# A change to a kernel

A Trainium2 kernel in Tile. Each change is traced through the code before it is run; then its result is given, and at the end why.

## The inputs

From the reference program:

~~~python
kernel_name = 'mk_seq_postln_d1_jaxref_r4_a786d5'
_drawn_inputs = setup_inputs
def setup_inputs(seed: int=0):
    np.random.seed(seed)
    _w = jnp.asarray
    def _L0_attn_setup():
        import jax, jax.numpy as jnp
        import numpy as np
        B, N, E, H = (2, 512, 256, 16)
        D = E // H
        LN_EPS = 1e-05
        key = jax.random.key(seed)
        k1, k2 = jax.random.split(key)
        x = jax.random.normal(k1, (B, N, E), dtype=jnp.float32)
        gamma = jnp.ones((E,), dtype=jnp.float32)
        beta = jnp.zeros((E,), dtype=jnp.float32)
        w_qkv = jax.random.normal(k2, (3 * E, E), dtype=jnp.float32) * E ** (-0.5)
        return {'x': x, 'gamma': gamma, 'beta': beta, 'w_qkv': w_qkv}
    _L0_attn_in = _L0_attn_setup()
    def _L0_ffn_setup():
        import jax, jax.numpy as jnp
        import numpy as np
        D_IN, D_HID = (256, 1024)
        def _ternary(key, shape):
            return jax.random.randint(key, shape, -1, 2).astype(jnp.float32)
        def _tlin(x, w, s):
            return jnp.einsum('bsi,oi->bso', x, w) * s
        key = jax.random.key(seed)
        ks = jax.random.split(key, 12)
        inv = lambda fan: 1.0 / np.sqrt(fan).astype(np.float32)
        return {'x': jax.random.normal(ks[0], (4, 512, D_IN), dtype=jnp.float32), 'w1_w': _ternary(ks[1], (D_HID, D_IN)), 'w1_s': jax.random.uniform(ks[2], (D_HID,), dtype=jnp.float32) * inv(D_IN), 'w2_w': _ternary(ks[3], (D_HID, D_IN)), 'w2_s': jax.random.uniform(ks[4], (D_HID,), dtype=jnp.float32) * inv(D_IN), 'h1_w': _ternary(ks[5], (D_HID, D_HID)), 'h1_s': jax.random.uniform(ks[6], (D_HID,), dtype=jnp.float32) * inv(D_HID), 'h2_w': _ternary(ks[7], (D_HID, D_HID)), 'h2_s': jax.random.uniform(ks[8], (D_HID,), dtype=jnp.float32) * inv(D_HID), 'w3_w': _ternary(ks[9], (D_IN, D_HID)), 'w3_s': jax.random.uniform(ks[10], (D_IN,), dtype=jnp.float32) * inv(D_HID)}
    _L0_ffn_in = _L0_ffn_setup()
    _d = {'L0_attn_x': _L0_attn_in['x'], 'L0_attn_gamma': _L0_attn_in['gamma'], 'L0_attn_beta': _L0_attn_in['beta'], 'L0_attn_w_qkv': _L0_attn_in['w_qkv'], 'L0_ffn_w1_w': _L0_ffn_in['w1_w'], 'L0_ffn_w1_s': _L0_ffn_in['w1_s'], 'L0_ffn_w2_w': _L0_ffn_in['w2_w'], 'L0_ffn_w2_s': _L0_ffn_in['w2_s'], 'L0_ffn_h1_w': _L0_ffn_in['h1_w'], 'L0_ffn_h1_s': _L0_ffn_in['h1_s'], 'L0_ffn_h2_w': _L0_ffn_in['h2_w'], 'L0_ffn_h2_s': _L0_ffn_in['h2_s'], 'L0_ffn_w3_w': _L0_ffn_in['w3_w'], 'L0_ffn_w3_s': _L0_ffn_in['w3_s']}
    _x0 = _d['L0_attn_x']
    _d['L0_attn_x'] = jax.random.normal(jax.random.fold_in(jax.random.key(seed), 1), (1, 4096, 256), dtype=_x0.dtype)
    del _x0
    return _d
def setup_inputs(seed=0):
    import zlib
    import numpy as np
    out = dict(_drawn_inputs(seed))
    spreads = {'L0_attn_gamma': (1.0, 0.2), 'L0_attn_beta': (0.0, 0.1)}
    factors = {'L0_ffn_w1_w': 8.0,
     'L0_ffn_w1_s': 8.0,
     'L0_ffn_w2_w': 8.0,
     'L0_ffn_w2_s': 8.0,
     'L0_ffn_h1_w': 8.0,
     'L0_ffn_h1_s': 8.0,
     'L0_ffn_h2_w': 8.0,
     'L0_ffn_h2_s': 8.0,
     'L0_ffn_w3_w': 8.0,
     'L0_ffn_w3_s': 8.0}
    for name, (base, spread) in spreads.items():
        noise = np.random.default_rng([zlib.crc32(name.encode()), seed]).standard_normal(out[name].shape)
        drawn = base * np.exp(spread * noise) if base else spread * noise
        out[name] = jnp.asarray(drawn.astype(out[name].dtype))
    for name, factor in factors.items():
        out[name] = (out[name] * factor).astype(out[name].dtype)
    return out
~~~

## The kernel

This version passes the check below. Parts that the changes do not touch are left out, as marked.

~~~python
from contextlib import ExitStack, contextmanager
import concourse.bass as bass
import concourse.tile as tile
from concourse import mybir
from concourse.masks import make_identity
F32 = mybir.dt.float32
FR = mybir.dt.float32r
AF = mybir.ActivationFunctionType
ALU = mybir.AluOpType
AX = mybir.AxisListType
PSUM = bass.MemoryType.PSUM
DRAM = bass.MemoryType.DRAM
N, E, H, D = 4096, 256, 16, 16
HID = 1024
HALF = 512
# ... lines 16 to 21 stand in the diff
QB = 4
EXTRA = 5.0
HOLD = 5
# ... lines 25 to 32 stand in the diff
TRANSPOSE = 0.14
BLOCK = 84.0
NEG = -3e38
WEIGHTS = (("w1T", 2, HID), ("w2T", 2, HID), ("h1T", 8, HID), ("h2T", 8, HID), ("w3T", 8, E))
def tokens(ap):
    return ap.rearrange("(t p) e -> p t e", p=P)
class Layer:
    def __init__(self, tc, a):
        self.tc, self.nc, self.a = tc, tc.nc, a
        self.last = {}
    def pool(self, ctx, name, bufs=1, **kw):
        return ctx.enter_context(self.tc.tile_pool(name=name, bufs=bufs, reuse_waits="tile", **kw))
    def after(self, inst, name):
        self.tc.add_manual_dep(
            inst, name, mybir.DependencyInfo(mybir.DependencyClass.NoSync, mybir.DependencyReason.DATA),
            reason="in order",
        )
    @contextmanager
    def in_order(self, *engines):
        block = self.nc.cur_bb.bb
        start = len(block.instructions)
        yield
        last = {}
        for i in block.instructions[start:]:
            if i.engine in engines:
                if i.engine in last:
                    self.after(i, last[i.engine])
                last[i.engine] = i.name
    def chain(self, key):
        inst = self.nc.cur_bb.bb.instructions[-1]
# ... lines 63 to 68 stand in the diff
            dram = self.pool(ctx, "dram", space=DRAM)
            cst = self.pool(ctx, "cst")
            self.small = self.pool(ctx, "small", 4)
            self.qaug = [dram.tile([H, 48, B], F32, name=f"qaug{b}") for b in range(NB)]
            self.kaug = [dram.tile([H, KR, B], F32, name=f"kaug{b}") for b in range(NB)]
            self.vaug = [dram.tile([NQ, P, 4, 4, D + 1], F32, name=f"vaug{b}") for b in range(NB)]
            self.attn = [dram.tile([B, E], F32, name=f"attn{b}") for b in range(NB)]
            self.ident = cst.tile([P, P], F32, name="ident")
            make_identity(nc, self.ident)
            self.mhalf = cst.tile([P, 4], F32, name="mhalf")
            nc.gpsimd.memset(self.mhalf, -0.5)
            self.wbad = cst.tile([P, 22], F32, name="wbad")
            self.wseq = (
                [("glu", g, 0) for g in range(4)]
                + [(n, g, k) for n in ("h1T", "h2T") for g in range(4) for k in range(2)]
                + [("w3T", 0, k) for k in range(2)]
            )
            self.sc = {}
            for n in ("w1_s", "w2_s", "h1_s", "h2_s"):
                self.sc[n] = cst.tile([P, 8], F32, name=n)
            self.w1_half = cst.tile([P, 8], F32, name="w1_half")
            self.s3 = cst.tile([P, E], F32, name="s3")
            with ExitStack() as fctx, self.in_order(mybir.EngineType.PE):
                self.layer(fctx)
            bad = self.verdict(cst)
            with tc.If(bad > 0), ExitStack() as gctx:
                self.general(gctx)
    def scales(self):
        for n, t in self.sc.items():
            self.nc.sync.dma_start(t, self.a[n].rearrange("(c p) -> p c", p=P))
        self.nc.gpsimd.tensor_scalar(self.w1_half, self.sc["w1_s"], 0.5, None, ALU.mult)
        s3 = self.a["w3_s"].rearrange("(o f) -> o f", o=1)
        self.nc.sync.dma_start(self.s3, s3.broadcast_to([P, E]))
    def layernorm(self, dst, src):
        nc, small = self.nc, self.small
        mv = small.tile([P, 4, 2], F32, name="mv")
        for t in range(4):
            st = small.tile([P, 6], F32, name="st")
            nc.vector.bn_stats(st, src[:, t])
            nc.vector.bn_aggr(mv[:, t], st)
        ve = small.tile([P, 4], F32, name="ve")
        nc.gpsimd.tensor_scalar(ve, mv[:, :, 1], EPS, None, ALU.add)
        rs = small.tile([P, 4], F32, name="rs")
        nc.gpsimd.tensor_tensor(rs, ve, self.mhalf, ALU.pow)
        mr = small.tile([P, 4], F32, name="mr")
        nc.vector.scalar_tensor_tensor(mr, mv[:, :, 0], -1.0, rs, ALU.mult, ALU.mult)
# ... lines 115 to 121 stand in the diff
            xb = wk.tile([P, 4, E], F32, name="xb")
            nc.sync.dma_start(xb, tokens(a["x"][b * B : (b + 1) * B]))
            self.layernorm(xb, xb)
            return xb
# ... lines 126 to 132 stand in the diff
                    xn[:, c], tp, AF.Identity, bias=bet[:, c : c + 1], scale=gam[:, c : c + 1]
                )
                yield 4 * TRANSPOSE, True
            xh = wk.tile([P, 2, B], FR, name="xh")
            nc.vector.tensor_copy(xh, xn)
            xl = wk.tile([P, 2, B], FR, name="xl")
            nc.vector.tensor_tensor(xl, xn, xh.bitcast(F32), ALU.subtract)
            parts[b] = xh, xl
        w = one.tile([P, 2, 3 * E], F32, name="wqkv")
# ... lines 142 to 146 left out
        parts = {}
        with self.tc.high_priority():
            xb = norm(0)
            yield from front(0, xb)
        xb = norm(1)
        wh = one.tile([P, 2, 3 * E], FR, name="wh")
        nc.vector.tensor_copy(wh, w)
        wl = one.tile([P, 2, 3 * E], FR, name="wl")
# ... lines 155 to 157 left out
        vst = [one.tile([P, NQ, 4, 4, D + 1], F32, name=f"vst{i}") for i in range(2)]
        for v in vst:
            nc.gpsimd.memset(v, 1.0)
        for b in range(NB):
# ... lines 162 to 173 stand in the diff
                nc.vector.tensor_tensor(kl, kp, kh.bitcast(F32), ALU.subtract)
                for g, i in enumerate(order):
                    for T in range(2):
# ... lines 177 to 183 stand in the diff
                        yield from front(b + 1, xb)
# ... lines 185 to 203 stand in the diff
        ctx = actx
        one = self.pool(ctx, "a1")
        small = self.pool(ctx, "as", 3)
        mk = self.pool(ctx, "mk", 2)
        sk = self.pool(ctx, "sk", 2)
# ... lines 209 to 215 stand in the diff
        self.tail = False
        self.ahead = 0.0
        finished = set()
        queue = list(ORDER[:-1])
        slots = [None] * SLOTS
        turn = 0
        project = self.projections(pctx)
        def piece():
            nonlocal project, turn
            if project:
                for x in project:
                    return x
                project = None
                pctx.close()
                self.feed_pools(fctx)
            for _ in range(SLOTS):
                if not slots[turn] and queue and queue[0] in finished:
                    slots[turn] = self.feed(queue.pop(0), turn)
                if slots[turn]:
# ... lines 235 to 261 stand in the diff
        tri = one.tile([P, P], FR, name="tri")
        nc.vector.tensor_copy(tri, tri_f)
        opsum = ps.tile([P, B], F32, name="opsum")
        nc.vector.memset(opsum, 0.0)
        self.scales()
        steps = [(qb, qd) for qb in ORDER for qd in range(NQ)]
        order = {
            "m": [(qb, qd, kb) for qb, qd in steps for kb in range(qb + 1)],
            "s": [(qb, qd, kb) for qb, qd in steps for kb in [qb] + list(range(qb))],
        }
        loaded, tiles = {"m": 0, "s": 0}, {}
        def fetch(kind, key):
            seq = order[kind]
            j = seq.index(key)
            while loaded[kind] < min(j + 2, len(seq)) and seq[loaded[kind]][2] <= self.projected:
                qb, qd, kb = nxt = seq[loaded[kind]]
                kt = (mk if kind == "m" else sk).tile([P, 2, B], FR, name=kind + "k")
# ... lines 279 to 285 stand in the diff
                    vt = sk.tile([P, 4, 4, D + 1], F32, name="vk")
                    nc.sync.dma_start(
                        vt.rearrange("p t h d -> p (t h d)"), self.vaug[kb][qd].rearrange("p t h d -> p (t h d)")
                    )
                tiles[kind, nxt] = kt, vt
                loaded[kind] += 1
# ... lines 292 to 302 stand in the diff
            for kb in range(qb + 1):
                kt, _ = fetch("m", (qb, qd, kb))
# ... lines 305 to 366 stand in the diff
            for j in range(4):
                nc.tensor.matmul(
                    opsum[32 * j : 32 * j + D + 1, lo:], vt[:, t, j], pt[j // 2][:, j % 2, lo:],
                    start=first, stop=last,
                )
            if not last:
                return
# ... lines 374 to 380 stand in the diff
                rl = small.tile([P, 4, 4], F32, name="rl")
                nc.vector.reciprocal(rl, trv[:, :, :, D])
                ao = wk.tile([P, 4, 4, D], F32, name="ao")
                nc.vector.tensor_tensor(ao, trv[:, :, :, 0:D], rl.unsqueeze(3).to_broadcast([P, 4, 4, D]), ALU.mult)
                nc.sync.dma_start(
                    tokens(self.attn[qb][:, qd * 64 : (qd + 1) * 64]), ao.rearrange("p t j d -> p t (j d)")
# ... lines 387 to 412 stand in the diff
                extra = min(EXTRA, 0.8 * size[i])
                lead = size[i] + extra
                yield False
# ... lines 416 to 483 stand in the diff
        for _ in self.feed(ORDER[-1], 0):
            pass
    def feed_pools(self, ctx):
        self.fw = [self.pool(ctx, f"fw{i}", 3, side="right") for i in range(SLOTS)]
        self.fa = self.pool(ctx, "fa", 4, side="right")
        self.fk = self.pool(ctx, "fk", side="right")
        self.ft = self.pool(ctx, "ft", 2, side="right")
        self.wtiles = [[], []]
    def weights(self, slot, n):
        while len(self.wtiles[slot]) < min(n, len(self.wseq)):
            wt = self.fw[slot].tile([P, 4, 256], FR, name="wt")
            for dst, src in self.sources(len(self.wtiles[slot]), wt):
                self.nc.gpsimd.dma_start(dst, src)
            self.wtiles[slot].append(wt)
        return self.wtiles[slot]
    def start(self, b, slot):
        nc, fk = self.nc, self.fk
        x1 = fk.tile([P, 4, E], F32, name=f"x1{slot}")
        nc.sync.dma_start(x1, tokens(self.a["x"][b * B : (b + 1) * B]))
        at = fk.tile([P, 4, E], F32, name="at")
        nc.sync.dma_start(at, tokens(self.attn[b]))
        nc.gpsimd.tensor_tensor(at, x1, at, ALU.add)
        self.layernorm(x1, at)
        return x1
    def sources(self, j, wt):
        n, g, k = self.wseq[j]
        cols = slice(256 * g, 256 * (g + 1))
        view = lambda name: self.a[name].rearrange("(k p) c -> p k c", p=P)
        if n == "glu":
            return [(wt[:, 2 * i : 2 * i + 2], view(("w1T", "w2T")[i])[:, :, cols]) for i in range(2)]
        return [(wt, view(n)[:, 4 * k : 4 * k + 4, cols])]
    def inspect(self, j, wt):
        nc = self.nc
        raw = self.traw.tile([P, 4, 256], F32, name="raw")
        for dst, src in self.sources(j, raw):
            nc.sync.dma_start(dst, src)
        nc.vector.scalar_tensor_tensor(
            raw, raw, 1.0, wt.bitcast(F32), ALU.mult, ALU.not_equal, accum_out=self.wbad[:, j : j + 1]
        )
# ... lines 523 to 532 stand in the diff
        def pause(n):
            until = self.clock + n
            while self.clock < until and not self.tail:
                yield None, True
        def split(src, hi, lo):
            eng = nc.vector if self.tail else nc.gpsimd
            eng.tensor_copy(hi, src)
            eng.tensor_tensor(lo, src, hi.bitcast(F32), ALU.subtract)
        def pair(pool=None):
# ... lines 542 to 611 stand in the diff
                    self.chain("table")
                self.hold = HOLD
                self.ahead += HOLD / 2
                h = [pair(), pair()]
# ... lines 616 to 639 stand in the diff
        nc.gpsimd.tensor_tensor(ys, ys, x1, ALU.add)
        self.layernorm(ys, ys)
        nc.sync.dma_start(tokens(a["out"][b * B : (b + 1) * B]), ys)
    def general(self, ctx):
        nc, a, sc = self.nc, self.a, self.sc
        fk = self.fk = self.pool(ctx, "fkg")
        fw = self.pool(ctx, "fwg")
        hp = self.pool(ctx, "hpg", 16)
        tmp = self.pool(ctx, "tmpg", 3)
        ps = self.pool(ctx, "fpsg", 8, space=PSUM)
        w = []
        for name, kc, cols in WEIGHTS:
            w.append(fw.tile([P, kc, cols], F32, name=name))
            nc.sync.dma_start(w[-1], a[name].rearrange("(k p) c -> p k c", p=P))
        w1, w2, h1, h2, w3 = w
        bank = lambda: ps.tile([P, B], F32, name="bank")
        def product(wt, c, parts):
            out = bank()
            for k, v in enumerate(parts):
                nc.tensor.matmul(out, wt[:, k, c * P : (c + 1) * P], v, start=k == 0, stop=k == len(parts) - 1)
            return out
        for b in range(NB):
            x1 = self.start(b, 0)
            xt = fk.tile([P, 2, B], F32, name="xt")
            for c in range(2):
                tp = bank()
# ... lines 666 to 670 left out
            for c in range(8):
# ... lines 672 to 674 left out
                h.append(hp.tile([P, B], F32, name="h"))
                nc.vector.scalar_tensor_tensor(h[-1], s2, sc["w2_s"][:, c : c + 1], g, ALU.mult, ALU.mult)
            for wt, sn in ((h1, "h1_s"), (h2, "h2_s")):
                parts, h = h, []
                for c in range(8):
                    s = product(wt, c, parts)
                    h.append(hp.tile([P, B], F32, name="h"))
                    nc.scalar.activation(h[-1], s, AF.Gelu, scale=sc[sn][:, c : c + 1])
            ys = fk.tile([P, 4, E], F32, name="ys")
            for u in range(2):
                yp = bank().rearrange("p (t e) -> p t e", e=E)
# ... lines 686 to 695 left out
    def verdict(self, cst):
        nc = self.nc
        with ExitStack() as ctx:
            ps = self.pool(ctx, "vps", space=PSUM)
            bad = cst.tile([P, 1], F32, name="bad")
            nc.vector.tensor_reduce(bad, self.wbad, AX.X, ALU.add)
            one = cst.tile([P, 1], F32, name="one")
# ... lines 703 to 710 left out
def kernel(**inputs):
# ... lines 712 to 727 left out
    aps = {
        k[:-3]: nc.dram_tensor(k, v.shape, mybir.dt.from_np(v.dtype), kind="ExternalInput").ap()
        for k, v in arrays.items()
    }
    aps["out"] = nc.dram_tensor("out", (N, E), F32, kind="ExternalOutput").ap()
# ... lines 733 to 736 left out
~~~

## The check

Each version is built for the chip and then run in the instruction-level simulator with its race detector on. The run must end, and the outputs must be finite and agree with the reference within bounds. A version can fail by a data race, a semaphore race, a deadlock, NaN or inf, wrong values, a read of memory that it has not written, or a refusal by the build. The simulator fills memory that was never written with NaN and refuses most reads of bytes that still belong to an earlier tile. Tile gives a tile its slot at its first write; tiles of one tag take their slots in the order in which the code first writes them, while other ready work may be reordered; a deadlock over slots is found when the kernel is built. The race detector takes semaphore waits and drains, with what follows from them, as order. Queue order serves between TensorE's matmuls and transposes, except in the row-tile case below; on another engine it does not order a compute instruction's write after an earlier compute instruction's read, whatever the distance. It also counts as data races, when nothing orders them, two engines on one PSUM bank and 32-partition quadrant, reads included; two matmuls from different row tiles of one tiling mode into one bank and quadrant; and two Pool instructions in which different Q7 cores both read or both write the same 16 partitions, the cores being counted from each operand's start partition. A wait on an engine's compute instruction covers its earlier compute instructions. Most reads of SBUF or PSUM bytes last written under another tensor's name are refused, padding included.

## Change 1, to the kernel above

~~~diff
--- before.py
+++ after.py
@@ -16,6 +16,7 @@
 EPS = 1e-5
 P = 128
 B = 512
+KH = P // 2
 NB = N // B
 NQ = H // 4
 KR = 50
@@ -25,8 +26,9 @@
 BACK = 0.06
 PB = 7
 SLOTS = 2
-ROW = 3
-EARLY = 2.0
+LAG = 3
+MOST = 4
+SLACK = 2.0
 ORDER = (0, 1, 3, 4, 5, 6, 7, 2)
 FIRST = 2
 MM = 0.233
@@ -63,6 +65,38 @@
         if key in self.last:
             self.after(inst, self.last[key])
         self.last[key] = inst.name
+    def duo(self):
+        return self.ps.tile([P, 2, B], F32, name="f", tag="f", bufs=4 if self.plain else 1)
+    def single(self):
+        if self.plain:
+            return self.duo()[:, 0]
+        return self.ps.tile([P, B], F32, name="s", tag="s", bufs=5)
+    def free(self):
+        while self.clock < self.taken and not self.plain:
+            yield None, True
+    def products2(self, outs, ops, cost):
+        n = len(ops[0])
+        if self.plain:
+            for out, op in zip(outs, ops):
+                for j, (w, x) in enumerate(op):
+                    self.nc.tensor.matmul(out, w, x, start=j == 0, stop=j == n - 1)
+                    if j % 8 == 7 or j == n - 1:
+                        yield cost * (j % 8 + 1), j == n - 1
+            return
+        for turn in range(2):
+            self.midway = turn == 1
+            while turn and not self.apart:
+                yield None, True
+            for j in range(n):
+                for e in range(2):
+                    rows = slice(P // 2 * e, P // 2 * (e + 1))
+                    w, x = ops[e ^ turn][j]
+                    self.nc.tensor.matmul(
+                        outs[e ^ turn], w[rows], x[rows], start=turn == j == 0, stop=turn == 1 and j == n - 1
+                    )
+                self.apart = False
+                self.midway = turn == 0 or j < n - 1
+                yield cost, j == n - 1
     def run(self):
         tc, nc, a = self.tc, self.nc, self.a
         with ExitStack() as ctx:
@@ -115,7 +149,7 @@
         for t in range(4):
             nc.scalar.activation(dst[:, t], src[:, t], AF.Identity, bias=mr[:, t : t + 1], scale=rs[:, t : t + 1])
     def projections(self, ctx):
-        nc, a, ps = self.nc, self.a, self.ps
+        nc, a = self.nc, self.a
         one = self.pool(ctx, "p1", side="right")
         wk = self.pool(ctx, "pw", 2, side="right")
         def norm(b):
@@ -126,7 +160,7 @@
         def front(b, xb):
             xn = wk.tile([P, 2, B], F32, name="xn", bufs=1)
             for c in range(2):
-                tp = ps.tile([P, B], F32, name="m", tag="m")
+                tp = self.single()
                 for t in range(4):
                     nc.tensor.transpose(tp[:, t * P : (t + 1) * P], xb[:, t, c * P : (c + 1) * P], self.ident)
                 nc.scalar.activation(
@@ -162,12 +196,14 @@
             xh, xl = parts.pop(b)
             prods = [(wh, xh, c) for c in range(2)] + [(wl, xh, c) for c in range(2)] + [(wh, xl, c) for c in range(2)]
             for off, dst, order in ((E, self.kaug, (0, 0, 1)), (0, self.qaug, (0, 1, 0))):
-                kp = ps.tile([P, 2, B], F32, name="s", tag="s", bufs=3)
-                for T in range(2):
-                    for n, (wp, xp, c) in enumerate(prods):
-                        nc.tensor.matmul(
-                            kp[:, T], wp[:, c, off + T * P : off + (T + 1) * P], xp[:, c], start=n == 0, stop=n == 5
-                        )
+                yield from self.free()
+                kp = self.duo()
+                yield from self.products2(
+                    [kp[:, T] for T in range(2)],
+                    [[(wp[:, c, off + T * P : off + (T + 1) * P], xp[:, c]) for wp, xp, c in prods] for T in range(2)],
+                    MM,
+                )
+                self.taken = self.clock + 4
                 kh = wk.tile([P, 2, B], FR, name="kh")
                 nc.scalar.copy(kh, kp)
                 kl = wk.tile([P, 2, B], FR, name="kl")
@@ -177,7 +213,6 @@
                         (nc.scalar if b == 0 and i == 0 else nc.sync).dma_start(
                             dst[b][8 * T : 8 * T + 8, 16 * g : 16 * g + 16, :], (kh, kl)[i][:, T].bitcast(F32)
                         )
-                yield 12 * MM, True
                 if dst is self.kaug:
                     nc.sync.dma_start(self.kaug[b][:, 48:KR, :], ones)
                     if b + 1 < NB:
@@ -185,19 +220,23 @@
                         if b + 2 < NB:
                             xb = norm(b + 2)
             v = vst[b % 2]
-            vps = ps.tile([P, 4, E], F32, name="s", tag="s", bufs=3)
-            for t in range(4):
-                for n, (wp, xp, c) in enumerate(prods):
-                    nc.tensor.matmul(
-                        vps[:, t], xp[:, c, t * P : (t + 1) * P], wp[:, c, 2 * E :], start=n == 0, stop=n == 5
-                    )
+            yield from self.free()
+            vps = self.duo().rearrange("p u (t e) -> p (u t) e", e=E)
+            for t in range(2):
+                yield from self.products2(
+                    [vps[:, u] for u in (t, t + 2)],
+                    [[(xp[:, c, u * P : (u + 1) * P], wp[:, c, 2 * E :]) for wp, xp, c in prods] for u in (t, t + 2)],
+                    MM / 2,
+                )
+            self.taken = self.clock + 3
             for t in range(4):
                 nc.scalar.copy(v[:, :, t, :, 0:D], vps[:, t].rearrange("p (q h d) -> p q h d", q=NQ, d=D))
             nc.sync.dma_start(
                 self.vaug[b].rearrange("q p t h d -> p q (t h d)"), v.rearrange("p q t h d -> p q (t h d)")
             )
             self.projected = b
-            yield 12 * MM, True
+            if self.plain:
+                yield 0.0, True
     def layer(self, ctx):
         nc = self.nc
         actx, pctx, fctx = ExitStack(), ExitStack(), ctx
@@ -209,7 +248,11 @@
         qp = self.pool(ctx, "qp", QB)
         pp = self.pool(ctx, "pp", PB)
         wk = self.pool(ctx, "aw", 2)
-        ps = self.ps = self.pool(ctx, "aps", space=PSUM)
+        sctx = ExitStack()
+        self.ps = self.pool(sctx, "sps", space=PSUM)
+        self.plain = self.apart = True
+        self.midway = False
+        self.taken = 0
         self.projected = -1
         self.clock = 0
         self.hold = 0
@@ -235,27 +278,29 @@
                     x = next(slots[turn], None)
                     if x is None:
                         slots[turn] = None
-                    elif x[0] is not None:
+                    elif x[0] is not None or self.midway:
                         return x
                 turn = (turn + 1) % SLOTS
             return None, True
         while self.projected < FIRST - 1:
             piece()
-        half = P // 2
+        sctx.close()
+        ps = self.ps = self.pool(ctx, "aps", space=PSUM)
+        self.plain = False
         pick_f = wk.tile([P, 2, P], F32, name="ao")
         nc.gpsimd.memset(pick_f, 0.0)
         tri_f = wk.tile([P, P], F32, name="ao")
         nc.gpsimd.memset(tri_f, NEG)
         for e in range(2):
-            rows = slice(half * e, half * (e + 1))
+            rows = slice(KH * e, KH * (e + 1))
             for i in range(2):
                 nc.vector.tensor_copy(
-                    pick_f[rows, i, half * i : half * (i + 1)], self.ident[rows, half * e : half * (e + 1)]
+                    pick_f[rows, i, KH * i : KH * (i + 1)], self.ident[rows, KH * e : KH * (e + 1)]
                 )
-            nc.gpsimd.memset(tri_f[rows, 0:half], 0.0)
+            nc.gpsimd.memset(tri_f[rows, 0:KH], 0.0)
             nc.gpsimd.affine_select(
-                out=tri_f[rows, 0:half], in_=tri_f[rows, 0:half], compare_op=ALU.is_ge, fill=NEG, base=0,
-                pattern=[[-1, half]], channel_multiplier=1,
+                out=tri_f[rows, 0:KH], in_=tri_f[rows, 0:KH], compare_op=ALU.is_ge, fill=NEG, base=0,
+                pattern=[[-1, KH]], channel_multiplier=1,
             )
         pick = one.tile([P, 2, P], FR, name="pick")
         nc.vector.tensor_copy(pick, pick_f)
@@ -279,7 +324,7 @@
                 for e in range(2):
                     hs = slice(4 * qd + e, 4 * qd + 4, 2)
                     nc.sync.dma_start(
-                        kt[half * e : half * e + KR].bitcast(F32), self.kaug[kb][hs].rearrange("r p t -> p r t")
+                        kt[KH * e : KH * e + KR].bitcast(F32), self.kaug[kb][hs].rearrange("r p t -> p r t")
                     )
                 vt = None
                 if kind == "s":
@@ -292,11 +337,12 @@
             return tiles[kind, key]
         qtile = {}
         def row_max(qb, qd):
+            nonlocal wa
             qt = qtile[qb, qd] = qp.tile([P, 2, B], FR, name="qt")
             for e in range(2):
                 hs = slice(4 * qd + e, 4 * qd + 4, 2)
                 nc.sync.dma_start(
-                    qt[half * e : half * e + 48].bitcast(F32), self.qaug[qb][hs].rearrange("r p t -> p r t")
+                    qt[KH * e : KH * e + 48].bitcast(F32), self.qaug[qb][hs].rearrange("r p t -> p r t")
                 )
             mp = small.tile([P, 2, 2, 4, NB], F32, name="mp")
             nc.gpsimd.memset(mp, NEG)
@@ -305,62 +351,62 @@
                 for t in range(4):
                     k1 = (t + 1) * P if kb == qb else B
                     for r in range(2):
-                        m = ps.tile([P, 2, B], F32, name="s", tag="s", bufs=3)
-                        for e in range(2):
-                            rows = slice(half * e, half * e + 48)
-                            nc.tensor.matmul(
-                                m[:, e, :k1], qt[rows, r, t * P : (t + 1) * P], kt[rows, r, :k1],
-                                start=True, stop=kb != qb,
-                            )
-                        for i in range(2 if kb == qb else 0):
-                            for e in range(2):
-                                rows = slice(half * e, half * (e + 1))
-                                nc.tensor.matmul(
-                                    m[:, e, k1 - P + half * i : k1], pick[rows, i], tri[rows, : P - half * i],
-                                    start=False, stop=i == 1,
-                                )
-                        nc.vector.tensor_reduce(mp[:, r, :, t, kb], m[:, :, :k1], AX.X, ALU.max)
-                        yield k1 / (2 * B)
+                        def half(e, kb=kb, kt=kt, t=t, k1=k1, r=r):
+                            m = self.single()
+                            rows = slice(KH * e, KH * e + 48)
+                            whole = slice(KH * e, KH * (e + 1))
+                            todo = [(m[:, :k1], qt[rows, r, t * P : (t + 1) * P], kt[rows, r, :k1])]
+                            if kb == qb:
+                                todo += [(m[:, k1 - P + KH * i : k1], pick[whole, i], tri[whole, : P - KH * i]) for i in range(2)]
+                            return todo, lambda: nc.vector.tensor_reduce(mp[:, r, e, t, kb : kb + 1], m[:, :k1], AX.X, ALU.max)
+                        yield half
+                        wa += k1 / (2 * B)
             mx = small.tile([P, 2, 2, 4], F32, name="mx")
             nc.vector.tensor_reduce(mx.rearrange("p e r t -> p r e t"), mp, AX.X, ALU.max)
             def rows():
-                tr = ps.tile([P, 2, B], F32, name="s", tag="s", bufs=3)[:, 0]
+                tr = self.single()
                 nc.tensor.transpose(tr[:16, :P], mx.rearrange("p e r t -> p (e r t)"), self.ident)
-                nm = small.tile([16, P], F32, name="nm")
+                nm = small.tile([16, P], F32, name="nm", bufs=2)
                 nc.scalar.mul(nm, tr[:16, :P], -1.0)
-                hl = small.tile([16, 2, P], FR, name="hl")
+                hl = small.tile([16, 2, P], FR, name="hl", bufs=2)
                 nc.scalar.mul(hl[:, 0], tr[:16, :P], -1.0)
                 nc.vector.tensor_tensor(hl[:, 1], nm, hl[:, 0].bitcast(F32), ALU.subtract)
                 for e in range(2):
                     for g in range(2):
-                        r0 = half * e + 48 + g
+                        r0 = KH * e + 48 + g
                         nc.sync.dma_start(
                             qt[r0 : r0 + 1].bitcast(F32).rearrange("o r (t q) -> o (r t) q", q=P),
                             hl[8 * e : 8 * e + 8, g].bitcast(F32),
                         )
-            late.append([2, rows])
-        def scores(qb, qd, kb, t):
+            late.append([self.clock + 5, rows])
+        def scores(qb, qd, kb, t, *ends_of):
             qt = qtile[qb, qd]
             kt, _ = fetch("s", (qb, qd, kb))
             lo = t * P if kb == qb else 0
-            pt = []
+            pt, done = [], []
             for r in range(2):
-                s = ps.tile([P, 2, B], F32, name="s", tag="s", bufs=3)
-                for e in range(2):
-                    rows = slice(half * e, half * e + KR)
-                    nc.tensor.matmul(
-                        s[:, e, lo:], kt[rows, r, t * P : (t + 1) * P], qt[rows, r, lo:], start=True, stop=True
-                    )
                 p = pp.tile([P, 2, B], F32, name="p")
-                nc.scalar.activation(p[:, :, lo:], s[:, :, lo:], AF.Exp, scale=0.25)
-                self.chain("table")
-                if kb == qb:
-                    nc.gpsimd.affine_select(
-                        out=p[:, :, lo : lo + P], in_=p[:, :, lo : lo + P], compare_op=ALU.is_ge,
-                        fill=0.0, base=0, pattern=[[0, 2], [1, P]], channel_multiplier=-1,
-                    )
                 pt.append(p)
-                yield pt
+                def half(e, r=r, p=p):
+                    s = self.single()
+                    rows = slice(KH * e, KH * e + KR)
+                    def finish():
+                        nonlocal left
+                        nc.scalar.activation(p[:, e, lo:], s[:, lo:], AF.Exp, scale=0.25)
+                        self.chain("table")
+                        done.append(e)
+                        if len(done) % 2:
+                            return
+                        if kb == qb:
+                            nc.gpsimd.affine_select(
+                                out=p[:, :, lo : lo + P], in_=p[:, :, lo : lo + P], compare_op=ALU.is_ge,
+                                fill=0.0, base=0, pattern=[[0, 2], [1, P]], channel_multiplier=-1,
+                            )
+                        if len(done) == 4:
+                            left -= 1
+                            pending.append((self.clock, qb, qd, kb, t, *ends_of, pt))
+                    return [(s[:, lo:], kt[rows, r, t * P : (t + 1) * P], qt[rows, r, lo:])], finish
+                yield half
         def product(qb, qd, kb, t, first, last, pt):
             lo = t * P if kb == qb else 0
             _, vt = tiles["s", (qb, qd, kb)]
@@ -374,7 +420,7 @@
             osb = wk.tile([P, B], F32, name="osb", bufs=1)
             nc.scalar.copy(osb, opsum)
             def divide():
-                tr = ps.tile([P, 2, B], F32, name="s", tag="s", bufs=3)[:, 0]
+                tr = self.single()
                 for t in range(4):
                     nc.tensor.transpose(tr[:, t * P : (t + 1) * P], osb[:, t * P : (t + 1) * P], self.ident)
                 trv = tr.rearrange("p (t j c) -> p t j c", j=4, c=32)
@@ -387,26 +433,27 @@
                 )
                 if qd == NQ - 1:
                     finished.add(qb)
-            late.append([2, divide])
+            late.append([self.clock + 6, divide])
         late = []
         begun, now, wa, wb = 0, 0, 0.0, 0.0
         size = [4 * qb + 2.5 for qb, _ in steps]
         left = sum(4 * (qb + 1) for qb, _ in steps)
+        ends = 4 * (steps[-1][0] + 1) * NQ
         whole = left - sum(4 * (qb + 1) for qb, _ in steps[: NQ * FIRST])
         self.done = 0.0
         lead = 0.0
         pending = []
         def ahead():
-            nonlocal begun, wa
+            nonlocal begun
             for s in steps:
                 while self.projected < s[0]:
-                    piece()
-                for w in row_max(*s):
-                    wa += w
-                    yield
+                    if piece()[0] is None:
+                        self.clock += 1
+                        apart()
+                yield from row_max(*s)
                 begun += 1
         def behind():
-            nonlocal now, wb, lead, left
+            nonlocal now, wb, lead
             for i, (qb, qd) in enumerate(steps):
                 now = i
                 grow = size[i + 1] - size[i] if i + 1 < len(steps) else 0
@@ -416,68 +463,99 @@
                 units = [(kb, t) for kb in [qb] + list(range(qb)) for t in range(4)]
                 for n, u in enumerate(units):
                     lead = size[i] + grow * n / len(units) + extra
-                    for pt in scores(qb, qd, *u):
+                    for half in scores(qb, qd, *u, n == 0, n + 1 == len(units)):
+                        yield half
                         wb += (4 - u[1]) / 8 if u[0] == qb else 0.5
                         self.ahead = max(0.0, self.ahead - BACK)
-                        if len(pt) == 2:
-                            left -= 1
-                            pending.append((self.clock, qb, qd, *u, n == 0, n + 1 == len(units), pt))
-                        yield True
         def products(n):
             for _ in range(n):
                 _, *x = pending.pop(0)
                 product(*x)
                 if x[5]:
                     break
-        def other():
+        def apart():
+            for e, m in enumerate([self.single(), self.single()]):
+                whole = slice(KH * e, KH * (e + 1))
+                nc.tensor.matmul(m[:, :P], pick[whole, 0], tri[whole], start=True, stop=True)
+            self.apart = True
+        def slot(*halves):
+            jobs = [h(e) for e, h in enumerate(halves)]
+            for n in range(max(len(todo) for todo, _ in jobs)):
+                for todo, _ in jobs:
+                    if n < len(todo):
+                        nc.tensor.matmul(*todo[n], start=n == 0, stop=n == len(todo) - 1)
+            for _, finish in jobs:
+                finish()
             self.clock += 1
-            ready = sum(x[0] + 1 < self.clock for x in pending)
-            if ready >= 2:
+            self.apart = True
+        def between(n=MOST):
+            if sum(x[0] + LAG <= self.clock for x in pending) >= 2:
                 products(2)
-            else:
-                owed = (NB - 1) * BLOCK * (1 - left / whole) - self.done
-                if (not project and owed < -EARLY or piece()[0] is None) and ready:
-                    products(1)
-            for x in late:
-                x[0] -= 1
+                self.apart = True
+                return hang(0)
+            if not project:
+                part = 1 - max(0, left - ends) / (whole - ends)
+                owed = max(0.0, part) * (NB - 1 - (left > ends)) * BLOCK + SLACK - self.done
+                n = min(n, int(owed / MM))
+            while n > 0:
+                x, stop = piece()
+                if x is None or stop:
+                    break
+                n -= 1
+            return hang(8)
+        def hang(over):
             n = 0
-            while late and late[0][0] <= 0:
-                late.pop(0)[1]()
-                n += 1
+            for x in list(late):
+                if self.clock >= x[0] + (over if x[1].__name__ == "divide" else 0):
+                    late.remove(x)
+                    x[1]()
+                    n += 1
             return n
         maxima, exps = ahead(), behind()
         next(exps)
-        row, starting, more = 0, True, True
+        starting, more = True, True
         while more:
             can_m = begun < min(now + QB - 1, len(steps))
             can_s = self.hold == 0 or not can_m
             if starting:
                 can_s = can_s and begun > now and not any(f.__name__ == "rows" for _, f in late)
-            if can_m and (wa < wb + lead + self.ahead or not can_s):
-                next(maxima, None)
+            short = wb + lead + self.ahead - wa
+            mj = sj = None
+            if can_m and (short > -2 or not can_s):
+                mj = next(maxima, None)
                 self.hold = max(0, self.hold - 1)
-            elif can_s:
+            if can_s and (short < 2 or mj is None):
                 if 2 * len(pending) + 2 > PB:
                     products(1)
-                got = next(exps, None)
-                more = got is not None
-                starting = got is False
-                if got is not True:
-                    continue
+                    self.apart = True
+                sj = next(exps, None)
+                more = sj is not None
+                starting = sj is False
+            if mj and sj:
+                slot(mj, sj)
+                between()
+                slot(sj, mj)
+            elif mj or sj:
+                slot(mj or sj, mj or sj)
+            elif starting and more:
+                self.clock += 1
             else:
-                row = ROW
-            row += 1
-            if row >= (ROW if can_m else ROW - 1):
-                row = other()
+                continue
+            between()
         while pending:
             products(1)
+            self.apart = True
+            while not piece()[1]:
+                pass
+        self.clock += 99
         while late:
             late.pop(0)[1]()
         while queue or any(slots):
             self.clock += 1
-            piece()
+            if piece()[0] is None and not self.apart:
+                apart()
         actx.close()
-        self.tail = True
+        self.tail = self.plain = True
         self.tacts = self.pool(fctx, "ta", 4)
         self.traw = self.pool(fctx, "tr", 2)
         self.tps = self.pool(fctx, "tps", 8, space=PSUM)
@@ -523,10 +601,15 @@
     def feed(self, b, slot):
         nc, a, sc, fk, ft = self.nc, self.a, self.sc, self.fk, self.ft
         self.wtiles[slot] = []
-        def bank():
+        def two():
             if self.tail:
-                return self.tps.tile([P, B], F32, name="bank")
-            return self.ps.tile([P, B], F32, name="m", tag="m")
+                return [self.tps.tile([P, B], F32, name="bank") for _ in range(2)]
+            f = self.duo()
+            return [f[:, i] for i in range(2)]
+        def run(*x):
+            for c, stop in self.products2(*x):
+                self.done += c or 0.0
+                yield c, stop
         def spent(c, stop=False):
             self.done += c
             return c, stop
@@ -542,70 +625,76 @@
             return [(pool or self.fa).tile([P, 4, B], FR, name=f"act{slot}") for _ in range(2)]
         x1 = self.start(b, slot)
         self.weights(slot, 2)
-        yield from pause(4)
+        yield from pause(16)
         xh = fk.tile([P, 2, B], FR, name="xh")
         xl = fk.tile([P, 2, B], FR, name="xl")
         for c in range(2):
-            tp = bank()
+            tp = self.tps.tile([P, B], F32, name="bank") if self.tail else self.single()
             for t in range(4):
                 nc.tensor.transpose(tp[:, t * P : (t + 1) * P], x1[:, t, c * P : (c + 1) * P], self.ident)
             nc.scalar.copy(xh[:, c], tp)
             nc.vector.tensor_tensor(xl[:, c], tp, xh[:, c].bitcast(F32), ALU.subtract)
             yield spent(4 * TRANSPOSE, True)
-        yield from pause(1)
+        yield from pause(4)
         h = []
         for c in range(8):
             if c % 4 == 0:
                 h.append(pair())
             wt = self.weights(slot, c // 2 + 2)[c // 2]
             cols = slice(P * (c % 2), P * (c % 2) + P)
-            for i in range(2):
-                s = bank()
-                for k in range(2):
-                    for n, x in enumerate((xh, xl)):
-                        nc.tensor.matmul(s, wt[:, 2 * i + k, cols], x[:, k], start=k == n == 0, stop=k == n == 1)
-                if i == 0:
-                    u = ft.tile([P, B], F32, name="u", bufs=1)
-                    nc.scalar.activation(u, s, AF.Identity, scale=self.w1_half[:, c : c + 1])
-                    th = ft.tile([P, B], F32, name="th")
-                    nc.scalar.activation(th, u, AF.Tanh)
-                    nc.vector.scalar_tensor_tensor(th, th, 1.0, u, ALU.add, ALU.mult)
-                else:
-                    nc.vector.scalar_tensor_tensor(th, s, sc["w2_s"][:, c : c + 1], th, ALU.mult, ALU.mult)
-                    split(th, *(x[:, c % 4] for x in h[-1]))
-                yield spent(4 * MM, True)
+            yield from self.free()
+            s, v = two()
+            yield from run(
+                (s, v), [[(wt[:, 2 * i + k, cols], x[:, k]) for k in range(2) for x in (xh, xl)] for i in range(2)], MM
+            )
+            self.taken = self.clock + 3
+            u = ft.tile([P, B], F32, name="u", bufs=1)
+            nc.scalar.activation(u, s, AF.Identity, scale=self.w1_half[:, c : c + 1])
+            w = ft.tile([P, B], F32, name="v", bufs=1)
+            nc.vector.tensor_scalar(w, v, sc["w2_s"][:, c : c + 1], None, ALU.mult)
+            th = ft.tile([P, B], F32, name="th")
+            nc.scalar.activation(th, u, AF.Tanh)
+            nc.vector.scalar_tensor_tensor(th, th, 1.0, u, ALU.add, ALU.mult)
+            (nc.vector if self.tail else nc.gpsimd).tensor_tensor(th, th, w, ALU.mult)
+            split(th, *(x[:, c % 4] for x in h[-1]))
             if self.tail and c % 2:
                 self.inspect(c // 2, wt)
-        yield from pause(2)
+        yield from pause(6)
         for j, sn in ((4, "h1_s"), (12, "h2_s")):
             parts, h = h, []
             if not self.tail:
                 raw = [self.fa.tile([P, 2, B], F32, name=f"raw{i}", bufs=1) for i in range(4)]
-            for c in range(8):
-                g = j + 2 * (c // 2)
+            for d in range(4):
+                g = j + 2 * d
                 wts = self.weights(slot, g + 3)[g : g + 2]
-                cols = slice(P * (c % 2), P * (c % 2) + P)
-                s = bank()
-                for k in range(8):
-                    hi, lo = parts[k // 4]
-                    for n, x in enumerate((hi, lo)):
-                        nc.tensor.matmul(
-                            s, wts[k // 4][:, k % 4, cols], x[:, k % 4], start=k == n == 0, stop=k == 7 and n == 1
-                        )
-                    if k == 3:
-                        yield spent(8 * MM)
+                yield from self.free()
+                outs = two()
+                ops = [
+                    [
+                        (wts[k // 4][:, k % 4, P * i : P * (i + 1)], x[:, k % 4])
+                        for k in range(8)
+                        for x in parts[k // 4]
+                    ]
+                    for i in range(2)
+                ]
+                yield from run(outs, ops, MM)
+                self.taken = self.clock + 3
                 if self.tail:
-                    if c % 2:
-                        for k in range(2):
-                            self.inspect(g + k, wts[k])
-                    if c % 4 == 0:
+                    for k in range(2):
+                        self.inspect(g + k, wts[k])
+                    if d % 2 == 0:
                         h.append(pair(self.tacts if j == 4 else None))
-                    th = ft.tile([P, B], F32, name="th")
-                    nc.scalar.activation(th, s, AF.Gelu, scale=sc[sn][:, c : c + 1])
-                    split(th, *(x[:, c % 4] for x in h[-1]))
-                else:
-                    nc.scalar.activation(raw[c // 2][:, c % 2], s, AF.Identity, scale=sc[sn][:, c : c + 1])
-                yield spent(8 * MM, True)
+                for i, s in enumerate(outs):
+                    c = 2 * d + i
+                    scale = sc[sn][:, c : c + 1]
+                    if self.tail:
+                        th = ft.tile([P, B], F32, name="th")
+                        nc.scalar.activation(th, s, AF.Gelu, scale=scale)
+                        split(th, *(x[:, c % 4] for x in h[-1]))
+                    elif i == 0:
+                        nc.scalar.activation(raw[d][:, i], s, AF.Identity, scale=scale)
+                    else:
+                        nc.vector.tensor_scalar(raw[d][:, i], s, scale, None, ALU.mult)
             if not self.tail:
                 for r in raw:
                     nc.scalar.activation(r, r, AF.Gelu)
@@ -616,24 +705,29 @@
                 for c in range(8):
                     split(raw[c // 2][:, c % 2], *(x[:, c % 4] for x in h[c // 4]))
                 self.weights(slot, g + 5)
-            yield from pause(9)
+            yield from pause(32)
         ys = fk.tile([P, 4, E], F32, name="at")
         wts = self.weights(slot, 22)[20:]
-        for u in range(2):
-            yp = bank().rearrange("p (t e) -> p t e", e=E)
-            for t in range(2):
-                q = (2 * u + t) * P
-                for k in range(8):
-                    hi, lo = h[k // 4]
-                    for n, x in enumerate((hi, lo)):
-                        nc.tensor.matmul(
-                            yp[:, t], x[:, k % 4, q : q + P], wts[k // 4][:, k % 4],
-                            start=k == n == 0, stop=k == 7 and n == 1,
-                        )
+        yield from self.free()
+        yps = [y.rearrange("p (t e) -> p t e", e=E) for y in two()]
+        for t in range(2):
+            yield from run(
+                [yp[:, t] for yp in yps],
+                [
+                    [
+                        (x[:, k % 4, (2 * u + t) * P : (2 * u + t + 1) * P], wts[k // 4][:, k % 4])
+                        for k in range(8)
+                        for x in h[k // 4]
+                    ]
+                    for u in range(2)
+                ],
+                MM / 2,
+            )
+        self.taken = self.clock + 4
+        for u, yp in enumerate(yps):
             nc.vector.tensor_tensor(
                 ys[:, 2 * u : 2 * u + 2], yp, self.s3.unsqueeze(1).to_broadcast([P, 2, E]), ALU.mult
             )
-            yield spent(4 * MM, True)
         if self.tail:
             for k in range(2):
                 self.inspect(20 + k, wts[k])
~~~

### Trace

1. Hunks in order.
 - Constants: `KH = 64`; `ROW`/`EARLY` go, `LAG`, `MOST`, `SLACK` come.
 - New helpers: `duo` (tag "f", two banks, bufs 4 or 1), `single` (tag "s", one bank, bufs 5), `free`, `products2`.
 - `front` and the projections: PSUM tiles now come from `single`/`duo`, matmuls go through `products2`.
 - `layer`: a first PSUM pool `sps` for blocks 0 and 1, closed before `aps`; `self.plain` turns False.
 - `piece`: also returns when `self.midway`.
 - `row_max`/`scores`: yield closures `half(e)`, each filling one bank from one 64-row half.
 - `rows`/`divide`: singles, with clock deadlines in `late`.
 - Scheduler: `apart`, `slot`, `between`, `hang`, two drain loops.
 - `feed`: two banks at once through `run`/`products2`; new tile "v"; longer pauses.

2. PSUM space. In the plain phase "f" has bufs 4 of two banks: 8. After `sctx.close()`, "f" takes 2, "s" takes 5 and `opsum` 1: 8 again. The tail has `tps` with 8, after `actx.close()`. This fits.

3. Does the first pool close on a live tile? The warm-up loop runs until `self.projected` is 1. In plain mode the generator stops at `yield 0.0, True` after `self.projected = b`, with the copies out of `vps` already emitted, and `front(2, ...)` ran inside block 1. No PSUM tile is held across the close.

4. Are the closures consistent? `slot(mj, sj)` runs mj with e=0 and sj with e=1; `slot(sj, mj)` runs the others. In `scores`, `done` reaches 2 after both halves of r=0, so `affine_select` sees both halves of `p`, and 4 after r=1, when `pending` is appended. `mp[:, r, e, t, kb:kb+1]` covers both e. `nonlocal wa` and `nonlocal left` find names of `layer`. Values agree with the old code.

5. Arithmetic of `products2`. For ops 0, turn 0 uses rows 0–63 and turn 1 rows 64–127; for ops 1 the reverse. `start=turn == j == 0` is true once per bank, `stop` once at the end. Both halves of K are summed. Correct as values.

6. Which row tile writes which bank? Turn 0: rows 0–63 into `outs[0]`, rows 64–127 into `outs[1]`. Turn 1: rows 0–63 into `outs[1]`, rows 64–127 into `outs[0]`. So one bank receives two row tiles of the same 64-row mode. The Trainium skill's PSUM page says that different row tiles cannot access one bank at the same time, that software must keep them apart, and that such pairs raise a collision or give wrong sums. Queue order is no order across row tiles in the check. The code's own device is `while turn and not self.apart`, which lets something else run between turn 0 and turn 1.

7. Does that device give order? After turn 0 ends, `between` breaks on `stop`, a `slot` runs two half-row matmuls into singles, and then turn 1 starts. The waits these matmuls bring are for readers of the singles five tiles earlier, whose matmuls precede the end of turn 0. No semaphore wait is seen that covers turn 0's last matmul. What can be said for it: the TensorE page has matmuls complete in program order, so a same-row matmul in between would push turn 1 behind. That is an engine property rather than a wait, and its standing with the detector is doubtful. This remains open; a plainer place follows.

8. Is the guard applied everywhere one bank changes row tile? It tests only when `turn` is 1. Two callers call `products2` twice on the same two banks: `vps` (`for t in range(2)`, columns t and t+2) and `yps` (`run([yp[:, t] for yp in yps], ...)`). At the end of t=0, turn 1, j=15, the last matmul is e=1: rows 64–127 into `outs[0]`, bank f0. The first of t=1, turn 0, is e=0: rows 0–63 into `outs[0]`, which is `yps[0][:, 1]`, again bank f0. No test of `apart` stands between them. The only separation is the caller honouring `stop`.

9. Which callers honour `stop`? `between` does: it breaks, and normally a `slot` follows. The loop `while pending` puts `products(1)`, a 128-row matmul, after each stop. But `while queue or any(slots)` reads only `piece()[0]` and acts only when it is `None`. A returned `(cost, True)` goes straight to the next `piece()`. `piece` returns before `turn = (turn + 1) % SLOTS`, so the same generator resumes.

10. Is a t boundary of `yps` reached in that loop? `queue` is 0, 1, 3, 4, 5, 6, 7. Feed 7 needs `finished` to hold 7, set in `divide` after step (7, 3). What is left then is qb=2: 4 steps of 12 units, two halves each, 96 slots, apart from a few clocks of starts and the overlap at its beginning.
 Feed 7 needs pauses of 16+4+6+32+32 = 90 clocks. Its products are 8×2×4 = 64 steps for the gate, 2×4×2×16 = 256 for h1 and h2, and 2×2×16 = 64 for w3: 384 steps, at most 4 per `between`, so at least 96 more clocks, plus the `taken` waits of 3 or so for each duo and the clocks spent on `products(2)`. That is over 186 clocks against about 100. So feed 7 is unfinished when the scores end, and its w3 part, the last, falls into the drain loop.

11. First trip there. t=0, turn 0 ends, `apart` is False, turn 1 yields None, `apart()` is emitted, and turn 1 runs 16 trips, each setting `apart` False. j=15 returns `(MM/2, True)`; it is not None. Next trip: `products2` for t=1 with turn 0 issues rows 0–63 into bank f0 directly behind rows 64–127 into bank f0. Operands `h` and `wts` were already waited for at t=0, and `yps` is the same tile, so no release wait arises. `in_order` only fixes program order by NoSync edges. The outputs are columns 0–255 and 256–511, but the rule goes by bank and quadrant. Nothing orders the pair.

12. Other places, briefly. `elif starting and more` runs `between` with no slot before it, so the same adjacency can occur for `vps` or `yps` there. The singles of `apart()` have no reader.

13. Remaining legality. `w` is written by VectorE from PSUM into SBUF, then GpSimd multiplies SBUF operands only: legal. `raw` is written by ScalarE and VectorE in disjoint halves before the Gelu. `apart` reads `pick` and `tri`, which are written before the scheduler begins.

14. Weighing. Values are right in arithmetic and space fits. The certain fault on any schedule is the adjacent pair of row tiles in bank f0 in the drain loop, with the turn switches of step 7 earlier if the detector wants a wait there. Both are the same class. Forecast: the detector reports a data race on PSUM between two TensorE row tiles.

Verdict before the run: it fails with a data race (chance of passing: 14 in 100).

### Result

The version failed with a data race.

~~~text
PsumBankConflict: PSUM bank conflict (core 0): PE WRITE(f_533) and the earlier PE WRITE(f_533) both use PSUM bank 7, partitions 0-31, and nothing orders them: the earlier instruction is PE instruction #156 and engine PE is only synchronized with PE instructions through #137. PSUM collision: two Tensor Engine matmuls from different row tiles (stationary operands at SBUF partitions 64 and 0, tiling mode 64x128) write the same PSUM bank quadrant (partitions 0-127 and 0-127) without ordering. The PE array runs different row tiles of one tiling mode concurrently; on trn2 this is NRT error 1004 (PSUM_COLLISION) at 4 or more fp32 columns per matmul and silently wrong sums at 1-2 columns.
Prior Instruction I-555 :  PE Matmult out=[dt.float32@f_533_set+512:[[1024, 128], [1, 512]]] in=[dt.float32r@xl_380_set+66048:[[1024, 64], [1, 512]], dt.float32r@wh_212_set+99456:[[1536, 64], [1, 128]]] start_tensor_calc=False stop_tensor_calc=False tile_size=(64, 128) tile_position=(64, 0) 
Current Instruction I-566 :  PE Matmult out=[dt.float32@f_533_set+512:[[1024, 128], [1, 512]]] in=[dt.float32r@xh_378_set:[[1024, 64], [1, 512]], dt.float32r@wh_212_set+384:[[1536, 64], [1, 128]]] start_tensor_calc=False stop_tensor_calc=False tile_size=(64, 128) tile_position=(0, 0) 
~~~

## Trying a fix

Step 7 left this open: #156 (I-555) ends turn 0 in `kp[:, 1]` from row 64; I-566 opens turn 1 there from row 0, with PE synchronized only through #137. A read after each turn supplies the wait, also for step 8's boundary; the singles of `apart()` get readers too.

~~~diff
--- before.py
+++ after.py
@@ -72,4 +72,6 @@
             return self.duo()[:, 0]
         return self.ps.tile([P, B], F32, name="s", tag="s", bufs=5)
+    def touch(self, bank):
+        self.nc.vector.tensor_copy(self.small.tile([P, 1], F32, name="edge", bufs=1), bank[:, :1])
     def free(self):
         while self.clock < self.taken and not self.plain:
@@ -95,4 +97,6 @@
                         outs[e ^ turn], w[rows], x[rows], start=turn == j == 0, stop=turn == 1 and j == n - 1
                     )
+                if j == n - 1:
+                    self.touch(outs[1 - turn])
                 self.apart = False
                 self.midway = turn == 0 or j < n - 1
@@ -478,4 +482,5 @@
                 whole = slice(KH * e, KH * (e + 1))
                 nc.tensor.matmul(m[:, :P], pick[whole, 0], tri[whole], start=True, stop=True)
+                self.touch(m)
             self.apart = True
         def slot(*halves):
~~~

`outs[1 - turn]` receives the turn's last matmul and the next turn's first one. VectorE waits for the former, and the latter must wait for VectorE's read of that bank, which covers both banks. The new tile takes one small slot of SBUF. The risks are a read in mid-accumulation, which the Trainium skill's PSUM page allows, the bank-wide dependency between different columns of `yps`, and an unrelated fault later in the run. Chance of passing: 73 in 100.

The patched version stopped with an error in the simulator.

~~~text
RuntimeError: Attempt to read from psum tensor f_533 but that data is in the middle of an accumulation group. 
~~~

### A second try, on top of the first

The run shows that the first patch fell short, while its cause stands untested. `touch(outs[1 - turn])` after turn 0 reads `f_533`, whose group opened with `start=turn == j == 0` and closes only at turn 1's last matmul; the simulator refuses a read between the two. The Trainium skill's PSUM page allows such a read on hardware, but the check does not. The order can instead come through another bank. Before each turn a closed matmul into a `single()` follows the earlier turn in the queue; VectorE reads it, so that read waits past the earlier turn. A second matmul over the same columns must wait for the read, and the new turn follows it. A last read follows the second matmul. All of it stands between two yields, so no slot is held across one.

~~~diff
--- before.py
+++ after.py
@@ -90,4 +90,9 @@
             while turn and not self.apart:
                 yield None, True
+            bank = self.single()
+            w, x = ops[0][0]
+            for _ in range(2):
+                self.nc.tensor.matmul(bank[:, :P], w[:KH], x[:KH, :P], start=True, stop=True)
+                self.touch(bank)
             for j in range(n):
                 for e in range(2):
@@ -97,6 +102,4 @@
                         outs[e ^ turn], w[rows], x[rows], start=turn == j == 0, stop=turn == 1 and j == n - 1
                     )
-                if j == n - 1:
-                    self.touch(outs[1 - turn])
                 self.apart = False
                 self.midway = turn == 0 or j < n - 1
~~~

Each matmul into the extra single is a closed group, so its reads are legal, and the second one's wait for VectorE covers the whole earlier turn, at the switch within `products2` and at the column boundary of `vps` and `yps` alike. No PSUM is added and every single has a reader. What remains is a slot cycle among the five singles, which looks excluded since each is read at once, and faults that neither run reached. Chance of passing: 77 in 100.

The patched version passed the check.

The run confirms the order through a second bank, at least as far as the check sees; no run tested the readers in `apart()` alone, and the patched version was not run on a chip. The fault is cured with more order than needed: a fresh pair's turn 0, as at `kp`, already waits for the previous pair's readers. The first try's read was refused inside an open group, so the wait that it was to bring was never judged. That group, in `outs[1]`, closes with turn 1's last matmul but one; the last one closes `outs[0]`.

## Why change 1 failed

Different row tiles of one mode may not write one bank and quadrant unordered, by the rule given in step 6 and by the message. Before the change each product bank took 128-row matmuls, and each score bank one row half between readers' waits.

For such writes that run concurrently, the PSUM page and the message give error 1004 at four or more fp32 columns per matmul. The TensorE page has matmuls complete in program order, but also has those of different row tiles run concurrently, so that order alone does not keep them apart. Whether the reported pair would still overlap after the matmuls issued in between is not shown.

The trace in hindsight. The forecast was right. Class right, but the pair ranked first was not the one reported. Steps 6 and 7 hold the reported one, the turn switch inside one `products2` call, and step 7 left it "open"; the message settles that matmuls issued in between give no order by themselves. Step 14 set the drain-loop pair of `yps` above it, though the turn switch comes far earlier, at a `kaug` projection. Step 7's "two half-row matmuls" is two to six: a diagonal maximum has three per half. Step 10's "about 100" is likely low: each maximum paired with a score costs two slots, and up to three steps of 24 can remain, since `begun > now` asks for only the first of the four before its scores start, so up to about 168; still under 186. Step 9 passes over the loop `while self.projected < s[0]` in `ahead()`, which also reads only `piece()[0]` and can meet the boundary of `vps`. The boundary pair and the readerless `apart()` singles of steps 8–12 were not reached by the failing run; the patched version puts a wait at the one and gives the other a reader.

To carry over. When matmuls from different row tiles of one tiling mode write one PSUM bank and quadrant, find, at each change of row tile, a semaphore wait or a drain that covers the previous tile's last matmul there; matmuls issued between give no order by themselves.
